# A change to a kernel

A Trainium2 kernel in raw Bass. Each change is traced through the code before it is run; then its result is given, and at the end why.

## The reference

~~~python
import numpy as np
import jax
import jax.numpy as jnp
def _softmax(x, axis=-1):
    return jax.nn.softmax(x, axis=axis)
def _gelu(x):
    return jax.nn.gelu(x, approximate=True)
def _silu(x):
    return jax.nn.silu(x)
def _sigmoid(x):
    return jax.nn.sigmoid(x)
def _layernorm(x, axis=-1, eps=1e-05):
    m = jnp.mean(x, axis=axis, keepdims=True)
    v = jnp.var(x, axis=axis, keepdims=True)
    return (x - m) / jnp.sqrt(v + eps)
def _scatter_add(tgt, idx, src, axis=0):
    return tgt.at[idx].add(src)
def _segment_sum(src, seg, n):
    return jax.ops.segment_sum(src, seg, n)
kernel_name = 'mk_adj_resnorm_d1_adj_r2_415a81'
def setup_inputs(seed: int=0):
    np.random.seed(seed)
    _w = jnp.asarray
    def _rec_inputs():
        import jax
        import jax.numpy as jnp
        _gk = jax.random.key(seed)
        x = 0.0002279 + 0.9999 * jax.random.normal(jax.random.fold_in(_gk, 1), (4096, 128), jnp.float32)
        _a = jax.random.bernoulli(jax.random.fold_in(_gk, 2), 0.00195312, (4096, 4096))
        _a = jnp.logical_or(_a, jnp.swapaxes(_a, -1, -2))
        _a = jnp.logical_or(_a, jnp.eye(4096, dtype=bool))
        adj = _a.astype(jnp.int32)
        return (x, adj)
    x, adj = _rec_inputs()
    def _L0_gnn_setup():
        import jax, jax.numpy as jnp
        import numpy as np
        N, D = (4096, 128)
        key = jax.random.key(seed)
        k1, k2, k3 = jax.random.split(key, 3)
        adj = jax.random.randint(k1, (N, N), 0, 2, dtype=jnp.int32)
        emb = jax.random.normal(k2, (N, D), dtype=jnp.float32)
        attn = jax.random.normal(k3, (2 * D, 1), dtype=jnp.float32)
        return {'adj': adj, 'emb': emb, 'attn': attn}
    _L0_gnn_all = _L0_gnn_setup()
    _L0_gnn_in = {k: v for k, v in _L0_gnn_all.items() if k in ('attn',)}
    del _L0_gnn_all
    return {'x': x, 'adj': adj, 'L0_gnn_attn': _L0_gnn_in['attn']}
def reference(x, adj, L0_gnn_attn):
    import jax
    import jax.numpy as jnp
    def _L0_gnn_ref(adj, emb, attn):
        import jax, jax.numpy as jnp
        import numpy as np
        N, D = (4096, 128)
        d = emb.shape[1]
        s_i = emb @ attn[:d]
        s_j = emb @ attn[d:]
        e = jax.nn.leaky_relu(s_i + s_j.T, negative_slope=0.2)
        neg_inf = jnp.float32(-1000000000.0)
        e = e + jnp.where(adj > 0, jnp.float32(0.0), neg_inf)
        alpha = jax.nn.softmax(e, axis=1)
        return alpha @ emb
    x = _layernorm(x + _L0_gnn_ref(adj, x, L0_gnn_attn), axis=-1)
    return x
_drawn_inputs = setup_inputs
def setup_inputs(seed=0):
    import zlib
    import numpy as np
    out = dict(_drawn_inputs(seed))
    spreads = {}
    factors = {}
    for name, (base, spread) in spreads.items():
        noise = np.random.default_rng([zlib.crc32(name.encode()), seed]).standard_normal(out[name].shape)
        drawn = base * np.exp(spread * noise) if base else spread * noise
        out[name] = jnp.asarray(drawn.astype(out[name].dtype))
    for name, factor in factors.items():
        out[name] = (out[name] * factor).astype(out[name].dtype)
    return out
~~~

## The kernel

This version passes the check below.

~~~python
import concourse.bass as bass
from concourse import mybir
from contextlib import ExitStack
def gat_kernel(nc: bass.Bass, x: bass.AP, adj: bass.AP, attn: bass.AP, out: bass.AP):
    fp32 = mybir.dt.float32
    i32 = mybir.dt.int32
    u8 = mybir.dt.uint8
    u32 = mybir.dt.uint32
    ALU = mybir.AluOpType
    ACT = mybir.ActivationFunctionType
    X = mybir.AxisListType.X
    P = 128
    N, D = x.shape
    D1 = D + 1
    PITCH = D + 2
    Q = 4
    B = 32
    K = 4
    F = 2
    QC = F * B * K
    STRIPE = Q * QC
    STRIPES = N // STRIPE
    SC = F * K
    CHUNKS = STRIPES * SC
    TILES = N // P
    T = 8
    ROWS = T * P
    BLOCKS = N // ROWS
    H = 2
    UROWS = ROWS // H
    G = UROWS // B
    UNITS = STRIPES * H
    ADJ_SLOTS = 4
    BYTE_SLOTS = 4
    W_SLOTS = 8
    TURN_AT = [4, 7]
    HALVED = 2
    HC = HALVED * SC
    FIRST_TURNS = {(0, 1, 4): (1, 0), (1, 0, 4): (1, 1), (1, 1, 3): (2, 0), (1, 1, 7): (2, 1)}
    LAST = 5
    GROUP = 2
    SLOPE = 0.2
    EPS = 1e-5
    NEG_INF = -1e9
    LEAST = 1e-37
    MOST = 1e28
    BANK = 512
    RB = N // BANK
    S_J_BY_ACT = 2
    S_I_BANK = [4, 5, 6, 0, 1, 2, 3, 7]
    WARM = 14
    adj_v = adj.rearrange("(u g a) (st q c) -> u st q a g c", g=G, a=B, q=Q, c=QC)
    xj_v = x.rearrange("(st q f b k) d -> q st b f (k d)", q=Q, f=F, b=B, k=K)
    xi_v = x.rearrange("(t p) d -> p t d", p=P)
    out_v = out.rearrange("(t p) d -> p t d", p=P)
    with ExitStack() as ctx:
        def sb(name, shape, dt):
            return ctx.enter_context(nc.sbuf_tensor(name, shape, dt))
        def sem(name):
            return ctx.enter_context(nc.semaphore(name))
        adj_in = sb("adj_in", [P, ADJ_SLOTS, G, QC], i32)
        mask_bytes = sb("mask_bytes", [P, BYTE_SLOTS, G, QC], u8)
        mask_t = sb("mask_t", [P, 2, F, ROWS, K], u8)
        weights = sb("weights", [P, W_SLOTS, ROWS], fp32)
        x_raw = sb("x_raw", [P, CHUNKS, D], fp32)
        xj = sb("xj", [P, CHUNKS, PITCH], fp32)
        q_row = sb("q_row", [P, N], fp32)
        prod = sb("prod", [P, CHUNKS, D], fp32)
        unused = sb("unused", [P, T, D], fp32)
        y = sb("y", [P, T, D], fp32)
        attn_i = sb("attn_i", [P, 1], fp32)
        attn_iw = sb("attn_iw", [P, P], fp32)
        attn_j = sb("attn_j", [P, D], fp32)
        ident = sb("ident", [P, P], fp32)
        ones = sb("ones", [P, P], fp32)
        s_j = sb("s_j", [P, CHUNKS], fp32)
        r_j = sb("r_j", [P, CHUNKS], fp32)
        d_j = sb("d_j", [P, CHUNKS], fp32)
        smax = sb("smax", [P, 2], fp32)
        shift = sb("shift", [P, 3], fp32)
        rden = sb("rden", [P, T], fp32)
        total = sb("total", [P, T], fp32)
        neg_mean = sb("neg_mean", [P, T], fp32)
        square_sum = sb("square_sum", [P, T], fp32)
        variance = sb("variance", [P, T], fp32)
        half = sb("half", [P, T], fp32)
        rstd = sb("rstd", [P, T], fp32)
        half_moments = sb("half_moments", [P, T, 6], fp32)
        moments = sb("moments", [P, T, 2], fp32)
        offset = sb("offset", [P, T], fp32)
        sig_bias = sb("sig_bias", [P, 1], fp32)
        worst = sb("worst", [P, T + 2], fp32)
        again = sb("again", [1, 1], i32)
        attn_col = sb("attn_col", [P, 1], fp32)
        attn_row = sb("attn_row", [P, D], fp32)
        s_i = sb("s_i", [P, TILES], fp32)
        neg_max = sb("neg_max", [P, 2], fp32)
        den = sb("den", [P, 2], fp32)
        deviation = sb("deviation", [P, 2], fp32)
        eps = sb("eps", [P, 1], fp32)
        xT_slot = W_SLOTS - N // ROWS
        xT = weights[:, xT_slot:, :].rearrange("p w i -> p (w i)")
        xi = prod
        rows = adj_in[:, :, :, :].rearrange("p s g c -> p s (g c)")
        adj_rows = rows[:, 0, :]
        scores = rows[:, 1, :].bitcast(fp32)
        leaky = rows[:, 2, :].bitcast(fp32)
        turned = rows[:, 3, :].bitcast(fp32)
        s_j_row = q_row
        banks = [ctx.enter_context(nc.psum_tensor(f"bank{i}", [P, BANK], fp32)) for i in range(8)]
        x_loaded = [sem(f"x_loaded{st}") for st in range(STRIPES)]
        attn_j_loaded = sem("attn_j_loaded")
        attn_loaded = sem("attn_loaded")
        first_half_loaded = sem("first_half_loaded")
        adj_loaded = [sem(f"adj_loaded{i}") for i in range(ADJ_SLOTS)]
        xi_loaded = sem("xi_loaded")
        y_free = sem("y_free")
        ident_zeroed = sem("ident_zeroed")
        consts_ready = sem("consts_ready")
        attn_wide = sem("attn_wide")
        xT_in_psum = sem("xT_in_psum")
        xT_ready = sem("xT_ready")
        s_i_in_psum = sem("s_i_in_psum")
        products_ready = sem("products_ready")
        s_j_ready = sem("s_j_ready")
        s_j_by_act_ready = sem("s_j_by_act_ready")
        first_bytes_ready = sem("first_bytes_ready")
        row_max_ready = sem("row_max_ready")
        max_turned = sem("max_turned")
        max_found = sem("max_found")
        max_spread = sem("max_spread")
        shift_ready = sem("shift_ready")
        factors_ready = sem("factors_ready")
        s_i_ready = sem("s_i_ready")
        q_ready = sem("q_ready")
        xj_scaled = sem("xj_scaled")
        bytes_ready = sem("bytes_ready")
        mask_ready = sem("mask_ready")
        weights_ready = sem("weights_ready")
        weights_used = sem("weights_used")
        tile_summed = sem("tile_summed")
        den_ready = sem("den_ready")
        rden_ready = sem("rden_ready")
        y_ready = sem("y_ready")
        total_ready = sem("total_ready")
        mean_ready = sem("mean_ready")
        squares_ready = sem("squares_ready")
        half_moments_ready = sem("half_moments_ready")
        moments_ready = sem("moments_ready")
        variance_ready = sem("variance_ready")
        rstd_ready = sem("rstd_ready")
        offset_ready = sem("offset_ready")
        out_ready = sem("out_ready")
        worst_ready = sem("worst_ready")
        worst_turned = sem("worst_turned")
        worst_found = sem("worst_found")
        again_ready = sem("again_ready")
        attn_again = sem("attn_again")
        wide_again = sem("wide_again")
        x_turned = sem("x_turned")
        x_turned_ready = sem("x_turned_ready")
        s_j_in_psum = sem("s_j_in_psum")
        s_j_row_ready = sem("s_j_row_ready")
        s_i_products = sem("s_i_products")
        adj_rows_free = sem("adj_rows_free")
        adj_rows_loaded = sem("adj_rows_loaded")
        score_step = sem("score_step")
        scores_ready = sem("scores_ready")
        probs_ready = sem("probs_ready")
        probs_turned = sem("probs_turned")
        turned_ready = sem("turned_ready")
        sum_ready = sem("sum_ready")
        row_step = sem("row_step")
        mean_again = sem("mean_again")
        squares_again = sem("squares_again")
        deviation_ready = sem("deviation_ready")
        scale_ready = sem("scale_ready")
        row_out_ready = sem("row_out_ready")
        row_stored = sem("row_stored")
        block = ctx.enter_context(nc.Block())
        @block.sync
        def _(sp):
            for st in range(STRIPES):
                for q in range(Q):
                    sp.dma_start(x_raw[B * q:B * (q + 1), st * SC:(st + 1) * SC, :].rearrange("b (f k) d -> b f (k d)", f=F),
                                 xj_v[q, st, :, :, :]).then_inc(x_loaded[st], 16)
            def load_unit(ib, u):
                for q in range(Q):
                    sp.dma_start(adj_in[B * q:B * (q + 1), u % ADJ_SLOTS, :, :],
                                 adj_v[bass.ds(ib * H + u % H, 1), u // H, q, :, :, :].rearrange("o a g c -> (o a) g c")
                                 ).then_inc(adj_loaded[u % ADJ_SLOTS], 16)
            for g, loaded in ((slice(0, G // 2), first_half_loaded), (slice(G // 2, G), adj_loaded[0])):
                for q in range(Q):
                    sp.dma_start(adj_in[B * q:B * (q + 1), 0, g, :], adj_v[0, 0, q, :, g, :]).then_inc(loaded, 16)
            for u in range(1, ADJ_SLOTS):
                load_unit(0, u)
            for u in range(ADJ_SLOTS, UNITS):
                if u == ADJ_SLOTS:
                    sp.wait_ge(first_bytes_ready, 2)
                else:
                    sp.wait_ge(bytes_ready, u - ADJ_SLOTS)
                load_unit(0, u)
            sp.wait_ge(row_max_ready, 1)
            sp.dma_start(xi[:, 0:T, :], xi_v[:, 0:T, :]).then_inc(y_free, 16)
            def load_block(ib):
                for u in range(UNITS):
                    sp.wait_ge(bytes_ready, ib * UNITS + (u - ADJ_SLOTS))
                    load_unit(ib, u)
            load_block(1)
            sp.dma_start(xi[:, T:, :], xi_v[:, T:, :]).then_inc(xi_loaded, 16)
            with sp.Fori(2, BLOCKS) as ib:
                load_block(ib)
            sp.wait_ge(again_ready, 1)
            with sp.If(sp.value_load(again[0:1, 0:1], min_val=0, max_val=1) > 0):
                sp.dma_start(attn_col[:], attn[D:2 * D, :]).then_inc(attn_again, 16)
                sp.dma_start(attn_row[:], attn[0:D, :].rearrange("d o -> o d").broadcast_to([P, D])).then_inc(attn_again, 16)
                with sp.Fori(0, TILES) as t:
                    sp.wait_ge(adj_rows_free, t + 1)
                    sp.dma_start(adj_rows, adj[bass.ds(t * P, P), :]).then_inc(adj_rows_loaded, 16)
        @block.gpsimd
        def _(pool):
            nc.gpsimd.memset(ident[:], 0.0).then_inc(ident_zeroed, 1)
            nc.gpsimd.memset(ones[:], 1.0)
            nc.gpsimd.memset(half[:], -0.5)
            nc.gpsimd.memset(sig_bias[:], -100.0)
            nc.gpsimd.memset(eps[:], EPS)
            nc.gpsimd.memset(worst[:], 0.0).then_inc(worst_ready, 1)
            pool.wait_ge(ident_zeroed, 1)
            nc.gpsimd.affine_select(out=ident[:], in_=ident[:], compare_op=ALU.not_equal, fill=1.0, base=0,
                                    pattern=[[-1, P]], channel_multiplier=1).then_inc(consts_ready, 1)
            pool.dma_start(attn_j[:], attn[D:2 * D, :].rearrange("d o -> o d").broadcast_to([P, D])
                           ).then_inc(attn_j_loaded, 16)
            pool.dma_start(attn_i[:], attn[0:D, :]).then_inc(attn_loaded, 16)
            def statistics(call, t0, n):
                g = slice(t0, t0 + n)
                pool.wait_ge(total_ready, call + 1)
                nc.gpsimd.tensor_scalar(neg_mean[:, g], total[:, g], -1.0 / D, 0.0,
                                        ALU.mult, ALU.add).then_inc(mean_ready, 1)
                pool.wait_ge(squares_ready, call + 1)
                nc.gpsimd.tensor_scalar(variance[:, g], square_sum[:, g], 1.0 / D, EPS,
                                        ALU.mult, ALU.add).then_inc(variance_ready, 1)
                pool.wait_ge(variance_ready, call + 1)
                nc.gpsimd.tensor_tensor(rstd[:, g], variance[:, g], half[:, g], ALU.pow).then_inc(rstd_ready, 1)
                pool.wait_ge(rstd_ready, call + 1)
                nc.gpsimd.tensor_tensor(offset[:, g], neg_mean[:, g], rstd[:, g], ALU.mult).then_inc(offset_ready, 1)
            for ib in range(BLOCKS - 1):
                statistics(ib, 0, T)
            half_n = half[:, 0:GROUP]
            for g in range(T // GROUP):
                v = slice(g * GROUP, (g + 1) * GROUP)
                pool.wait_ge(moments_ready, (g + 1) * GROUP)
                nc.gpsimd.tensor_scalar(variance[:, v], moments[:, v, 1], 1.0, EPS,
                                        ALU.mult, ALU.add)
                nc.gpsimd.tensor_scalar(neg_mean[:, v], moments[:, v, 0], -1.0, 0.0,
                                        ALU.mult, ALU.add).then_inc(variance_ready, 1)
                pool.wait_ge(variance_ready, BLOCKS + g)
                nc.gpsimd.tensor_tensor(rstd[:, v], variance[:, v], half_n, ALU.pow).then_inc(rstd_ready, 1)
                pool.wait_ge(rstd_ready, BLOCKS + g)
                nc.gpsimd.tensor_tensor(offset[:, v], neg_mean[:, v], rstd[:, v], ALU.mult).then_inc(offset_ready, 1)
        @block.scalar
        def _(act):
            for m in range(CHUNKS // K):
                act.wait_ge(xT_in_psum, m + 1)
                nc.scalar.copy(xT[:, m * BANK:(m + 1) * BANK], banks[m % 4][:, :]).then_inc(xT_ready, 1)
                if m == CHUNKS // K - F:
                    act.wait_ge(products_ready, S_J_BY_ACT + 1)
                    for s in range(SC):
                        c = S_J_BY_ACT * SC + s
                        last = nc.scalar.activation(unused[:, s, :], prod[:, c, :], ACT.Identity, accum_out=s_j[:, c:c + 1])
                    last.then_inc(s_j_by_act_ready, 1)
            act.wait_ge(shift_ready, 1)
            nc.scalar.activation(d_j[:], s_j[:], ACT.Exp, bias=shift[:, 1:2], scale=SLOPE).then_inc(factors_ready, 1)
            nc.scalar.activation(r_j[:], s_j[:], ACT.Exp, bias=shift[:, 0:1], scale=1 - SLOPE)
            nc.scalar.activation(xj[:, :, D], s_j[:], ACT.Exp, bias=shift[:, 1:2], scale=SLOPE)
            q_row_v = q_row[:, :].rearrange("p (st q f b k) -> p st f k q b", q=Q, f=F, b=B, k=K)
            def s_i_piece(rb):
                act.wait_ge(s_i_in_psum, rb + 1)
                nc.scalar.activation(q_row_v[:, rb // F, rb % F, :, :, :],
                                     banks[S_I_BANK[rb]][:, :].rearrange("p (k q b) -> p k q b", k=K, q=Q),
                                     ACT.Relu, bias=shift[:, 2:3]).then_inc(s_i_ready, 1)
            def q_factors(first, last):
                nc.scalar.activation(q_row[:, first:last], q_row[:, first:last], ACT.Exp,
                                     scale=SLOPE - 1).then_inc(q_ready, 1)
            for rb in range(ROWS // BANK):
                s_i_piece(rb)
            act.wait_ge(s_i_ready, ROWS // BANK)
            q_factors(0, UROWS)
            for rb in range(3, 7):
                s_i_piece(rb)
            q_factors(UROWS, ROWS)
            def to_bytes(ib, st, first=False):
                for h in range(H):
                    u = st * H + h
                    if first and u == 0:
                        continue
                    if first and u == 2:
                        s_i_piece(2)
                        s_i_piece(7)
                    act.wait_ge(adj_loaded[u % ADJ_SLOTS], 16 * Q * (ib * (UNITS // ADJ_SLOTS) + u // ADJ_SLOTS + 1))
                    if not first:
                        act.wait_ge(mask_ready, ib * UNITS + (u - BYTE_SLOTS + 1))
                    nc.scalar.activation(mask_bytes[:, u % BYTE_SLOTS, :, :], adj_in[:, u % ADJ_SLOTS, :, :],
                                         ACT.Sigmoid, bias=sig_bias[:], scale=200.0).then_inc(bytes_ready, 1)
            def sum_rows(call, ib, t0, n):
                act.wait_ge(y_ready, ib * T + (t0 + n))
                for t in range(t0, t0 + n):
                    last = nc.scalar.activation(unused[:, t, :], y[:, t, :], ACT.Identity, accum_out=total[:, t:t + 1])
                last.then_inc(total_ready, 1)
            def sum_squares(call, t0, n):
                act.wait_ge(mean_ready, call + 1)
                for t in range(t0, t0 + n):
                    last = nc.scalar.activation(unused[:, t, :], y[:, t, :], ACT.Square, bias=neg_mean[:, t:t + 1],
                                                accum_out=square_sum[:, t:t + 1])
                last.then_inc(squares_ready, 1)
            def normalise(call, ib, t0, n):
                act.wait_ge(offset_ready, call + 1)
                for t in range(t0, t0 + n):
                    last = nc.scalar.activation(y[:, t, :], y[:, t, :], ACT.Identity, bias=offset[:, t:t + 1],
                                                scale=rstd[:, t:t + 1])
                last.then_inc(out_ready, 1)
                act.wait_ge(out_ready, call + 1)
                act.wait_ge(xi_loaded, 16)
                act.dma_start(out_v[:, bass.ds(ib * T + t0, n), :], y[:, t0:t0 + n, :]).then_inc(y_free, 16)
            to_bytes(0, 0, first=True)
            to_bytes(0, 1, first=True)
            to_bytes(0, 2)
            act.wait_ge(s_i_ready, RB)
            q_factors(ROWS, N)
            to_bytes(0, 3)
            with act.Fori(1, BLOCKS) as ib:
                to_bytes(ib, 0)
                to_bytes(ib, 1)
                sum_rows(ib - 1, ib - 1, 0, T)
                to_bytes(ib, 2)
                sum_squares(ib - 1, 0, T)
                to_bytes(ib, 3)
                normalise(ib - 1, ib - 1, 0, T)
            ib = BLOCKS - 1
            for g in range(T // GROUP):
                normalise(ib + g, ib, g * GROUP, GROUP)
            act.wait_ge(y_free, 16 * (1 + ib + T // GROUP))
            act.wait_ge(again_ready, 1)
            with act.If(act.value_load(again[0:1, 0:1], min_val=0, max_val=1) > 0):
                for m in range(TILES // 4):
                    act.wait_ge(x_turned, m + 1)
                    nc.scalar.copy(turned[:, m * BANK:(m + 1) * BANK], banks[m % 4][:, :]).then_inc(x_turned_ready, 1)
                for rb in range(RB):
                    act.wait_ge(s_j_in_psum, rb + 1)
                    nc.scalar.copy(s_j_row[:, rb * BANK:(rb + 1) * BANK], banks[rb][:, :]).then_inc(s_j_row_ready, 1)
                with act.Fori(0, TILES) as t:
                    act.wait_ge(scores_ready, t + 1)
                    nc.scalar.activation(scores, scores, ACT.Exp, bias=neg_max[:, 1:2],
                                         accum_out=den[:, 0:1]).then_inc(probs_ready, 1)
                    for m in range(CHUNKS // 4):
                        act.wait_ge(probs_turned, t * (CHUNKS // 4) + (m + 1))
                        nc.scalar.copy(turned[:, m * BANK:(m + 1) * BANK], banks[m % 4][:, :]).then_inc(turned_ready, 1)
                    act.wait_ge(mean_again, t + 1)
                    nc.scalar.activation(unused[:, 0, :], y[:, 0, :], ACT.Square, bias=neg_mean[:, 0:1],
                                         accum_out=square_sum[:, 0:1]).then_inc(squares_again, 1)
                    act.wait_ge(squares_again, t + 1)
                    nc.scalar.activation(deviation[:, 0:1], square_sum[:, 0:1], ACT.Sqrt, bias=eps[:],
                                         scale=1.0 / D).then_inc(deviation_ready, 1)
                    act.wait_ge(scale_ready, t + 1)
                    nc.scalar.activation(y[:, 1, :], y[:, 0, :], ACT.Identity, bias=offset[:, 0:1],
                                         scale=deviation[:, 1:2]).then_inc(row_out_ready, 1)
                    act.wait_ge(row_out_ready, t + 1)
                    act.dma_start(out[bass.ds(t * P, P), :], y[:, 1, :]).then_inc(row_stored, 16)
                    act.wait_ge(row_stored, 16 * t + 16)
        @block.vector
        def _(dve):
            def sum_products(st):
                c = slice(st * SC, (st + 1) * SC)
                dve.wait_ge(products_ready, st + 1)
                nc.vector.reduce_sum(s_j[:, c], prod[:, c, :], X).then_inc(s_j_ready, 1)
            dve.wait_ge(attn_j_loaded, 16)
            for st in range(STRIPES):
                dve.wait_ge(x_loaded[st], 16 * Q)
                c = slice(st * SC, (st + 1) * SC)
                nc.vector.tensor_tensor(prod[:, c, :], x_raw[:, c, :], attn_j[:].unsqueeze(1).broadcast_to([P, SC, D]),
                                        ALU.mult).then_inc(products_ready, 1)
                if st == 0:
                    dve.wait_ge(attn_loaded, 16)
                    dve.wait_ge(consts_ready, 1)
                    nc.vector.tensor_scalar(attn_iw[:], ones[:], attn_i[:], None, ALU.mult).then_inc(attn_wide, 1)
                elif st - 1 != S_J_BY_ACT:
                    sum_products(st - 1)
            sum_products(STRIPES - 1)
            def first_bytes(half):
                g = slice(half * G // 2, (half + 1) * G // 2)
                dve.wait_ge(adj_loaded[0] if half else first_half_loaded, 16 * Q)
                nc.vector.tensor_scalar(mask_bytes[:, 0, g, :], adj_in[:, 0, g, :], 0.0, None,
                                        ALU.is_gt).then_inc(first_bytes_ready, 1)
            dve.wait_ge(s_j_ready, STRIPES - 1)
            dve.wait_ge(s_j_by_act_ready, 1)
            nc.vector.reduce_max(smax[:, 0:1], s_j[:], X).then_inc(row_max_ready, 1)
            first_bytes(0)
            dve.wait_ge(max_turned, 1)
            nc.vector.reduce_max(smax[0:1, 1:2], banks[7][0:1, 0:P], X).then_inc(max_found, 1)
            dve.wait_ge(max_spread, 1)
            nc.vector.tensor_scalar(shift[:, 0:1], banks[7][:, P:P + 1], SLOPE - 1, None, ALU.mult)
            nc.vector.tensor_scalar(shift[:, 1:2], banks[7][:, P:P + 1], -SLOPE, None, ALU.mult)
            nc.vector.tensor_copy(shift[:, 2:3], banks[7][:, P:P + 1]).then_inc(shift_ready, 1)
            def scale_xj(st):
                c = slice(st * SC, (st + 1) * SC)
                nc.vector.tensor_tensor(xj[:, c, 0:D], x_raw[:, c, :], d_j[:, c].unsqueeze(2).broadcast_to([P, SC, D]),
                                        ALU.mult).then_inc(xj_scaled, 1)
            def turn_unit(ib, st, h, first=False):
                u = st * H + h
                if first:
                    dve.wait_ge(first_bytes_ready, 2)
                else:
                    dve.wait_ge(bytes_ready, ib * UNITS + u)
                src = mask_bytes[:, u % BYTE_SLOTS, :, :].bitcast(u32).rearrange("p g (f w) -> p g f w", w=B)
                dst = mask_t[:, st % 2, :, :, :].rearrange("p f i k -> p f (i k)").bitcast(u32)
                nc.vector.transpose(dst[:, :, h * UROWS:(h + 1) * UROWS].rearrange("p f (g a) -> p g f a", a=B),
                                    src).then_inc(mask_ready, 1)
            def residual(ib, final=False):
                dve.wait_ge(y_free, 16 * ib + 16)
                def denominator(t):
                    if t < T - 1:
                        dve.wait_ge(tile_summed, ib * (T - 1) + (t + 1))
                    else:
                        dve.wait_ge(weights_used, ib * CHUNKS + CHUNKS)
                    nc.vector.tensor_scalar(rden[:, t:t + 1], banks[t][:, D:D1], LEAST, None, ALU.max).then_inc(den_ready, 1)
                def invert(t):
                    dve.wait_ge(den_ready, ib * T + (t + 1))
                    nc.vector.reciprocal(rden[:, t:t + 1], rden[:, t:t + 1]).then_inc(rden_ready, 1)
                def add_x(t):
                    dve.wait_ge(rden_ready, ib * T + (t + 1))
                    nc.vector.scalar_tensor_tensor(y[:, t, :], banks[t][:, 0:D], rden[:, t:t + 1],
                                                   xi[:, bass.ds(ib * T + t, 1), :].rearrange("p o d -> p (o d)"),
                                                   ALU.mult, ALU.add).then_inc(y_ready, 1)
                if final:
                    for t in range(T):
                        denominator(t)
                        invert(t)
                        add_x(t)
                        dve.wait_ge(y_ready, ib * T + (t + 1))
                        nc.vector.bn_stats(half_moments[:, t, :], y[:, t, :]).then_inc(half_moments_ready, 1)
                        dve.wait_ge(half_moments_ready, t + 1)
                        nc.vector.bn_aggr(moments[:, t, :], half_moments[:, t, :]).then_inc(moments_ready, 1)
                else:
                    for t in range(T + 1):
                        if t < T:
                            denominator(t)
                        if t >= 1:
                            add_x(t - 1)
                        if t < T:
                            invert(t)
                dve.wait_ge(worst_ready, ib + 1)
                nc.vector.tensor_tensor(worst[:, 0:T], worst[:, 0:T], rden[:], ALU.max).then_inc(worst_ready, 1)
            def weigh(ib, c, rows, first=False):
                if not first or c >= W_SLOTS:
                    dve.wait_ge(weights_used, ib * CHUNKS + (c - W_SLOTS + 1))
                nc.vector.scalar_tensor_tensor(
                    weights[:, c % W_SLOTS, rows], q_row[:, bass.ds(ib * ROWS + rows.start, rows.stop - rows.start)],
                    r_j[:, c:c + 1], mask_t[:, c // SC % 2, c % SC // K, rows, c % K],
                    ALU.max, ALU.mult).then_inc(weights_ready, 1)
            def stripe(ib, st, first=False, final=False):
                dve.wait_ge(mask_ready, ib * UNITS + (st + 1) * H)
                for s in range(SC):
                    c = st * SC + s
                    weigh(ib, c, slice(0, ROWS), first)
                    if s in TURN_AT and not (final and st == STRIPES - 1):
                        dve.wait_ge(weights_ready, ib * CHUNKS + (st * SC + HC))
                        if st + 1 < STRIPES:
                            turn_unit(ib, st + 1, TURN_AT.index(s))
                        else:
                            turn_unit(ib + 1, 0, TURN_AT.index(s))
                    if first and s == 2 and st + 1 < STRIPES:
                        scale_xj(st + 1)
                    if not first and c == W_SLOTS - LAST - 1:
                        residual(ib - 1)
            for st in range(HALVED):
                for h in range(H):
                    if st == 0:
                        if h == 0:
                            dve.wait_ge(factors_ready, 1)
                            scale_xj(0)
                            first_bytes(1)
                        turn_unit(0, 0, h, first=h == 0)
                        dve.wait_ge(q_ready, h + 1)
                    dve.wait_ge(mask_ready, st * H + h + 1)
                    for s in range(SC):
                        if st == 0 and h == 0 and s == xT_slot:
                            dve.wait_ge(s_i_in_psum, RB)
                        weigh(0, st * SC + s, slice(h * UROWS, (h + 1) * UROWS), first=True)
                        if h == 0 and s == SC // 2:
                            scale_xj(st + 1)
                        if (st, h, s) in FIRST_TURNS:
                            st1, h1 = FIRST_TURNS[st, h, s]
                            if st1 >= 2:
                                dve.wait_ge(weights_ready, 2 * (st1 - 1) * SC)
                            turn_unit(0, st1, h1)
            for st in range(HALVED, STRIPES):
                stripe(0, st, first=True)
            dve.wait_ge(q_ready, H + 1)
            with dve.Fori(1, BLOCKS - 1) as ib:
                for st in range(STRIPES):
                    stripe(ib, st)
            for st in range(STRIPES):
                stripe(BLOCKS - 1, st, final=True)
            residual(BLOCKS - 1, final=True)
            dve.wait_ge(worst_ready, BLOCKS + 1)
            nc.vector.reduce_max(worst[:, T:T + 1], worst[:, 0:T], X).then_inc(worst_found, 1)
            dve.wait_ge(worst_turned, 1)
            nc.vector.reduce_max(worst[0:1, T + 1:T + 2], banks[0][0:1, 0:P], X).then_inc(worst_found, 1)
            dve.wait_ge(worst_found, 2)
            nc.vector.tensor_scalar(again[:], worst[0:1, T + 1:T + 2], MOST, None, ALU.is_gt).then_inc(again_ready, 1)
            dve.wait_ge(again_ready, 1)
            with dve.If(dve.value_load(again[0:1, 0:1], min_val=0, max_val=1) > 0):
                dve.wait_ge(attn_again, 32)
                nc.vector.tensor_scalar(attn_iw[:], ones[:], attn_col[:], None, ALU.mult).then_inc(wide_again, 1)
                nc.vector.tensor_tensor(leaky.rearrange("p (t d) -> p t d", t=TILES), xi[:],
                                        attn_row[:].unsqueeze(1).broadcast_to([P, TILES, D]),
                                        ALU.mult).then_inc(s_i_products, 1)
                dve.wait_ge(s_i_products, 1)
                nc.vector.reduce_sum(s_i[:], leaky.rearrange("p (t d) -> p t d", t=TILES), X).then_inc(adj_rows_free, 1)
                dve.wait_ge(adj_rows_free, 1)
                dve.wait_ge(s_j_row_ready, RB)
                with dve.Fori(0, TILES) as t:
                    nc.vector.tensor_scalar(scores, s_j_row[:], s_i[:, bass.ds(t, 1)], None, ALU.add).then_inc(score_step, 1)
                    dve.wait_ge(score_step, t * 4 + 1)
                    nc.vector.scalar_tensor_tensor(leaky, scores, SLOPE, scores, ALU.mult, ALU.max).then_inc(score_step, 1)
                    dve.wait_ge(score_step, t * 4 + 2)
                    dve.wait_ge(adj_rows_loaded, 16 * t + 16)
                    nc.vector.tensor_scalar(scores, adj_rows, 0.0, NEG_INF, ALU.is_le, ALU.mult).then_inc(adj_rows_free, 1)
                    dve.wait_ge(adj_rows_free, t + 2)
                    nc.vector.tensor_tensor(scores, scores, leaky, ALU.add).then_inc(score_step, 1)
                    dve.wait_ge(score_step, t * 4 + 3)
                    nc.vector.reduce_max(neg_max[:, 0:1], scores, X).then_inc(score_step, 1)
                    dve.wait_ge(score_step, t * 4 + 4)
                    nc.vector.tensor_scalar(neg_max[:, 1:2], neg_max[:, 0:1], -1.0, None, ALU.mult).then_inc(scores_ready, 1)
                    dve.wait_ge(sum_ready, t + 1)
                    nc.vector.reciprocal(den[:, 1:2], den[:, 0:1]).then_inc(row_step, 1)
                    dve.wait_ge(row_step, t * 4 + 1)
                    nc.vector.scalar_tensor_tensor(y[:, 0, :], banks[4][:, 0:D], den[:, 1:2],
                                                   xi[:, bass.ds(t, 1), :].rearrange("p o d -> p (o d)"),
                                                   ALU.mult, ALU.add).then_inc(row_step, 1)
                    dve.wait_ge(row_step, t * 4 + 2)
                    nc.vector.reduce_sum(total[:, 0:1], y[:, 0, :], X).then_inc(row_step, 1)
                    dve.wait_ge(row_step, t * 4 + 3)
                    nc.vector.tensor_scalar(neg_mean[:, 0:1], total[:, 0:1], -1.0 / D, None, ALU.mult).then_inc(mean_again, 1)
                    dve.wait_ge(deviation_ready, t + 1)
                    nc.vector.reciprocal(deviation[:, 1:2], deviation[:, 0:1]).then_inc(row_step, 1)
                    dve.wait_ge(row_step, t * 4 + 4)
                    nc.vector.tensor_tensor(offset[:, 0:1], neg_mean[:, 0:1], deviation[:, 1:2],
                                            ALU.mult).then_inc(scale_ready, 1)
                    dve.wait_ge(row_stored, 16 * t + 16)
        @block.tensor
        def _(pe):
            pe.wait_ge(consts_ready, 1)
            for _ in range(WARM):
                nc.tensor.transpose(banks[7][:, 0:P], ident[:], ident[:])
            def turn_x(m):
                if m % F == 0:
                    pe.wait_ge(x_loaded[m // F], 16 * Q)
                if m >= 4:
                    pe.wait_ge(xT_ready, m - 3)
                for k in range(K):
                    last = nc.tensor.transpose(banks[m % 4][:, k * P:(k + 1) * P], x_raw[:, m * K + k, :], ident[:])
                last.then_inc(xT_in_psum, 1)
            def s_i_piece(rb):
                pe.wait_ge(attn_wide, 1)
                bank = S_I_BANK[rb]
                pe.wait_ge(xT_ready, max(rb + 1, bank + 5 if bank < 4 else 0))
                nc.tensor.matmul(banks[bank][:, :], attn_iw[:], xT[:, rb * BANK:(rb + 1) * BANK],
                                 start=True, stop=True).then_inc(s_i_in_psum, 1)
            for m in range(CHUNKS // K):
                turn_x(m)
                if m in (2, 4, 5):
                    s_i_piece((2, 4, 5).index(m))
            s_i_piece(3)
            pe.wait_ge(row_max_ready, 1)
            nc.tensor.transpose(banks[7][0:1, 0:P], smax[:, 0:1], ident[:]).then_inc(max_turned, 1)
            s_i_piece(4)
            pe.wait_ge(max_found, 1)
            nc.tensor.matmul(banks[7][:, P:P + 1], ones[0:1, :], smax[0:1, 1:2], start=True, stop=True).then_inc(max_spread, 1)
            s_i_piece(5)
            s_i_piece(6)
            pe.wait_ge(shift_ready, 1)
            s_i_piece(7)
            def product(c, t):
                return nc.tensor.matmul(banks[t][:, 0:D1], weights[:, c % W_SLOTS, t * P:(t + 1) * P],
                                        xj[:, c, 0:D1], start=(c == 0), stop=(c == CHUNKS - 1))
            def row_block(ib, first=False):
                for c in range(HC if first else 0, CHUNKS - LAST):
                    if first and c % SC == 0:
                        pe.wait_ge(xj_scaled, c // SC + 1)
                    pe.wait_ge(weights_ready, ib * CHUNKS + (HC + c + 1))
                    for t in range(T):
                        if c == 0:
                            pe.wait_ge(y_ready, (ib - 1) * T + (t + 1))
                        last = product(c, t)
                    last.then_inc(weights_used, 1)
                for t in range(T):
                    for c in range(CHUNKS - LAST, CHUNKS):
                        if t == 0:
                            pe.wait_ge(weights_ready, ib * CHUNKS + (HC + c + 1))
                        last = product(c, t)
                        if t == T - 1:
                            last.then_inc(weights_used, 1)
                    if t < T - 1:
                        last.then_inc(tile_summed, 1)
            for st in range(HALVED):
                pe.wait_ge(xj_scaled, st + 1)
                for h in range(H):
                    if st == 0:
                        pe.wait_ge(s_i_ready, RB if h else RB - 2)
                    for s in range(SC):
                        pe.wait_ge(weights_ready, (st * H + h) * SC + s + 1)
                        for t in range(h * T // H, (h + 1) * T // H):
                            last = product(st * SC + s, t)
                        if h == H - 1:
                            last.then_inc(weights_used, 1)
            row_block(0, first=True)
            with pe.Fori(1, BLOCKS) as ib:
                row_block(ib)
            pe.wait_ge(worst_found, 1)
            nc.tensor.transpose(banks[0][0:1, 0:P], worst[:, T:T + 1], ident[:]).then_inc(worst_turned, 1)
            pe.wait_ge(again_ready, 1)
            with pe.If(pe.value_load(again[0:1, 0:1], min_val=0, max_val=1) > 0):
                for m in range(TILES // 4):
                    if m >= 4:
                        pe.wait_ge(x_turned_ready, m - 3)
                    for k in range(4):
                        last = nc.tensor.transpose(banks[m % 4][:, k * P:(k + 1) * P], xi[:, m * 4 + k, :], ident[:])
                    last.then_inc(x_turned, 1)
                pe.wait_ge(x_turned_ready, TILES // 4)
                pe.wait_ge(wide_again, 1)
                for rb in range(RB):
                    nc.tensor.matmul(banks[rb][:, :], attn_iw[:], turned[:, rb * BANK:(rb + 1) * BANK],
                                     start=True, stop=True).then_inc(s_j_in_psum, 1)
                pe.wait_ge(s_j_row_ready, RB)
                with pe.Fori(0, TILES) as t:
                    pe.wait_ge(probs_ready, t + 1)
                    for m in range(CHUNKS // 4):
                        if m >= 4:
                            pe.wait_ge(turned_ready, t * (CHUNKS // 4) + (m - 3))
                        for k in range(4):
                            c = m * 4 + k
                            last = nc.tensor.transpose(banks[m % 4][:, k * P:(k + 1) * P],
                                                       scores[:, c * P:(c + 1) * P], ident[:])
                        last.then_inc(probs_turned, 1)
                    pe.wait_ge(turned_ready, t * (CHUNKS // 4) + CHUNKS // 4)
                    for c in range(CHUNKS):
                        last = nc.tensor.matmul(banks[4][:, 0:D], turned[:, c * P:(c + 1) * P], xi[:, c, :],
                                                start=(c == 0), stop=(c == CHUNKS - 1))
                    last.then_inc(sum_ready, 1)
_INS = ['x', 'adj', 'L0_gnn_attn']
def kernel(**inputs):
    import numpy as _np
    import concourse.bacc as _bacc
    from concourse import mybir as _mybir
    from concourse.bass_utils import run_bass_kernel_spmd as _run
    nc = _bacc.Bacc("TRN2", target_bir_lowering=False, num_devices=1)
    arrays, args = {}, []
    for name in _INS:
        a = _np.ascontiguousarray(inputs[name])
        arrays[f"in_{name}_dram"] = a
        args.append(nc.dram_tensor(f"in_{name}_dram", a.shape, _mybir.dt.from_np(a.dtype), kind="ExternalInput").ap())
    args.append(nc.dram_tensor("out_0_dram", (4096, 128), _mybir.dt.float32, kind="ExternalOutput").ap())
    gat_kernel(nc, *args)
    r = _run(nc, [arrays], core_ids=[0])
    return r.results[0]["out_0_dram"]
~~~

## The check

Each version is built for the chip and then run in the instruction-level simulator with its race detector on. The run must end, and the outputs must be finite and agree with the reference within bounds. A version can fail by a data race, a semaphore race, a deadlock, NaN or inf, wrong values, a read of memory that it has not written, or a refusal by the build. The simulator fills memory that was never written with NaN and refuses most reads of bytes that still belong to an earlier tile.

## Change 1, to the kernel above

~~~diff
--- before.py
+++ after.py
@@ -46,7 +46,7 @@
     MOST = 1e28
     BANK = 512
     RB = N // BANK
-    S_J_BY_ACT = 2
+    S_J_BY_ACT = 1
     S_I_BANK = [4, 5, 6, 0, 1, 2, 3, 7]
     WARM = 14
     adj_v = adj.rearrange("(u g a) (st q c) -> u st q a g c", g=G, a=B, q=Q, c=QC)
@@ -133,6 +133,7 @@
         factors_ready = sem("factors_ready")
         s_i_ready = sem("s_i_ready")
         q_ready = sem("q_ready")
+        first_xj_scaled = sem("first_xj_scaled")
         xj_scaled = sem("xj_scaled")
         bytes_ready = sem("bytes_ready")
         mask_ready = sem("mask_ready")
@@ -262,7 +263,7 @@
             for m in range(CHUNKS // K):
                 act.wait_ge(xT_in_psum, m + 1)
                 nc.scalar.copy(xT[:, m * BANK:(m + 1) * BANK], banks[m % 4][:, :]).then_inc(xT_ready, 1)
-                if m == CHUNKS // K - F:
+                if m == 2:
                     act.wait_ge(products_ready, S_J_BY_ACT + 1)
                     for s in range(SC):
                         c = S_J_BY_ACT * SC + s
@@ -288,6 +289,10 @@
             for rb in range(3, 7):
                 s_i_piece(rb)
             q_factors(UROWS, ROWS)
+            def scale_xj(st):
+                for c in range(st * SC, (st + 1) * SC):
+                    last = nc.scalar.activation(xj[:, c, 0:D], x_raw[:, c, :], ACT.Copy, scale=d_j[:, c:c + 1])
+                last.then_inc(xj_scaled, 1)
             def to_bytes(ib, st, first=False):
                 for h in range(H):
                     u = st * H + h
@@ -301,6 +306,8 @@
                         act.wait_ge(mask_ready, ib * UNITS + (u - BYTE_SLOTS + 1))
                     nc.scalar.activation(mask_bytes[:, u % BYTE_SLOTS, :, :], adj_in[:, u % ADJ_SLOTS, :, :],
                                          ACT.Sigmoid, bias=sig_bias[:], scale=200.0).then_inc(bytes_ready, 1)
+                    if first and 2 <= u < 2 + STRIPES - 1:
+                        scale_xj(u - 1)
             def sum_rows(call, ib, t0, n):
                 act.wait_ge(y_ready, ib * T + (t0 + n))
                 for t in range(t0, t0 + n):
@@ -323,7 +330,7 @@
                 act.dma_start(out_v[:, bass.ds(ib * T + t0, n), :], y[:, t0:t0 + n, :]).then_inc(y_free, 16)
             to_bytes(0, 0, first=True)
             to_bytes(0, 1, first=True)
-            to_bytes(0, 2)
+            to_bytes(0, 2, first=True)
             act.wait_ge(s_i_ready, RB)
             q_factors(ROWS, N)
             to_bytes(0, 3)
@@ -393,27 +400,29 @@
             dve.wait_ge(s_j_ready, STRIPES - 1)
             dve.wait_ge(s_j_by_act_ready, 1)
             nc.vector.reduce_max(smax[:, 0:1], s_j[:], X).then_inc(row_max_ready, 1)
-            first_bytes(0)
             dve.wait_ge(max_turned, 1)
             nc.vector.reduce_max(smax[0:1, 1:2], banks[7][0:1, 0:P], X).then_inc(max_found, 1)
             dve.wait_ge(max_spread, 1)
             nc.vector.tensor_scalar(shift[:, 0:1], banks[7][:, P:P + 1], SLOPE - 1, None, ALU.mult)
             nc.vector.tensor_scalar(shift[:, 1:2], banks[7][:, P:P + 1], -SLOPE, None, ALU.mult)
             nc.vector.tensor_copy(shift[:, 2:3], banks[7][:, P:P + 1]).then_inc(shift_ready, 1)
-            def scale_xj(st):
-                c = slice(st * SC, (st + 1) * SC)
-                nc.vector.tensor_tensor(xj[:, c, 0:D], x_raw[:, c, :], d_j[:, c].unsqueeze(2).broadcast_to([P, SC, D]),
-                                        ALU.mult).then_inc(xj_scaled, 1)
-            def turn_unit(ib, st, h, first=False):
-                u = st * H + h
-                if first:
-                    dve.wait_ge(first_bytes_ready, 2)
-                else:
-                    dve.wait_ge(bytes_ready, ib * UNITS + u)
-                src = mask_bytes[:, u % BYTE_SLOTS, :, :].bitcast(u32).rearrange("p g (f w) -> p g f w", w=B)
+            first_bytes(0)
+            dve.wait_ge(factors_ready, 1)
+            nc.vector.tensor_tensor(xj[:, 0:SC, 0:D], x_raw[:, 0:SC, :], d_j[:, 0:SC].unsqueeze(2).broadcast_to([P, SC, D]),
+                                    ALU.mult).then_inc(first_xj_scaled, 1)
+            def turn(st, h, groups):
+                src = mask_bytes[:, (st * H + h) % BYTE_SLOTS, :, :].bitcast(u32).rearrange("p g (f w) -> p g f w", w=B)
                 dst = mask_t[:, st % 2, :, :, :].rearrange("p f i k -> p f (i k)").bitcast(u32)
-                nc.vector.transpose(dst[:, :, h * UROWS:(h + 1) * UROWS].rearrange("p f (g a) -> p g f a", a=B),
-                                    src).then_inc(mask_ready, 1)
+                dst = dst[:, :, h * UROWS:(h + 1) * UROWS].rearrange("p f (g a) -> p g f a", a=B)
+                return nc.vector.transpose(dst[:, groups, :, :], src[:, groups, :, :])
+            def turn_unit(ib, st, h):
+                dve.wait_ge(bytes_ready, ib * UNITS + (st * H + h))
+                turn(st, h, slice(0, G)).then_inc(mask_ready, 1)
+            dve.wait_ge(first_bytes_ready, 1)
+            turn(0, 0, slice(0, G // 2))
+            first_bytes(1)
+            dve.wait_ge(first_bytes_ready, 2)
+            turn(0, 0, slice(G // 2, G)).then_inc(mask_ready, 1)
             def residual(ib, final=False):
                 dve.wait_ge(y_free, 16 * ib + 16)
                 def denominator(t):
@@ -467,26 +476,19 @@
                             turn_unit(ib, st + 1, TURN_AT.index(s))
                         else:
                             turn_unit(ib + 1, 0, TURN_AT.index(s))
-                    if first and s == 2 and st + 1 < STRIPES:
-                        scale_xj(st + 1)
                     if not first and c == W_SLOTS - LAST - 1:
                         residual(ib - 1)
             for st in range(HALVED):
                 for h in range(H):
                     if st == 0:
-                        if h == 0:
-                            dve.wait_ge(factors_ready, 1)
-                            scale_xj(0)
-                            first_bytes(1)
-                        turn_unit(0, 0, h, first=h == 0)
+                        if h == 1:
+                            turn_unit(0, 0, h)
                         dve.wait_ge(q_ready, h + 1)
                     dve.wait_ge(mask_ready, st * H + h + 1)
                     for s in range(SC):
                         if st == 0 and h == 0 and s == xT_slot:
                             dve.wait_ge(s_i_in_psum, RB)
                         weigh(0, st * SC + s, slice(h * UROWS, (h + 1) * UROWS), first=True)
-                        if h == 0 and s == SC // 2:
-                            scale_xj(st + 1)
                         if (st, h, s) in FIRST_TURNS:
                             st1, h1 = FIRST_TURNS[st, h, s]
                             if st1 >= 2:
@@ -603,7 +605,10 @@
                     if t < T - 1:
                         last.then_inc(tile_summed, 1)
             for st in range(HALVED):
-                pe.wait_ge(xj_scaled, st + 1)
+                if st == 0:
+                    pe.wait_ge(first_xj_scaled, 1)
+                else:
+                    pe.wait_ge(xj_scaled, st)
                 for h in range(H):
                     if st == 0:
                         pe.wait_ge(s_i_ready, RB if h else RB - 2)
~~~

### Trace

1. The hunks in order, with F=2, B=32, K=4, QC=256, STRIPES=4, SC=8, CHUNKS=32, T=8, BLOCKS=4, H=2, UROWS=512, G=16, UNITS=8, HC=16.
- `S_J_BY_ACT` goes 2 → 1: s_j columns and prod chunks 8..15.
- New semaphore `first_xj_scaled`.
- The ACT sums move from m == 6 to m == 2.
- New ACT `scale_xj`: xj, x_raw, d_j, `xj_scaled`.
- `to_bytes` calls it for u = 2, 3, 4 when `first`.
- `to_bytes(0, 2)` becomes `first=True`: mask_bytes slots 0 and 1.
- DVE: `first_bytes(0)` moves after the shift; stripe 0 of xj increments `first_xj_scaled`; the turn of unit 0 is split in halves.
- DVE `scale_xj` calls are removed from `stripe` and the first loops.
- PE: the first loop waits on `first_xj_scaled` for st 0 and `xj_scaled` ≥ st for st 1.

2. Does the changed sum assignment balance? `elif st - 1 != S_J_BY_ACT` now skips stripe 1, so DVE sums stripes 0, 2, 3: `s_j_ready` reaches 3, the wait is `STRIPES - 1` = 3. ACT writes s_j[8:16] and gives `s_j_by_act_ready` 1. Count closes.

3. Does the earlier ACT wait stall anything? At m == 2 ACT waits `products_ready` ≥ 2. DVE produces stripes 0 and 1 after `x_loaded`, `attn_j_loaded`, `attn_loaded` and `consts_ready`, none from ACT. PE keeps to `xT_ready` ≥ m - 3 meanwhile. No cycle. The later load of xi[:, 0:8], which aliases prod chunks 0..7, waits for `row_max_ready`, and that follows both sums. Closed.

4. Operands of the new ACT scaling: `xj[:, c, 0:D]` from `x_raw[:, c, :]`, both SBUF fp32 [128,128], with `scale=d_j[:, c:c + 1]`, a per-partition pointer, which the Trainium skill's ScalarE page allows. Who wrote d_j? ACT's own Exp, before the s_i pieces; `act.wait_ge(s_i_ready, ROWS // BANK)` afterwards waits for later ACT instructions in a strict FIFO. x_raw reached ACT transitively: PE waited on every `x_loaded` before `xT_in_psum` 8, and ACT waited on that. Column D is disjoint from 0:D. No fault here.

5. The split turn of unit 0. `first_bytes(0)` gives `first_bytes_ready` 1, then `turn(0, 0, slice(0, G // 2))` covers groups 0..7; `first_bytes(1)` gives 2, and the second turn covers 8..15 and gives `mask_ready` 1. dst after rearrangement is [128, 16, 2, 32] and src [128, 16, 2, 32]; halves are [128, 8, 2, 32] on both sides. The bytes are written before each read with a wait. `mask_ready` for the unit is still one increment, so later counts hold.

6. The changed call `to_bytes(0, 2, first=True)`. The guarded line is:
`if not first: act.wait_ge(mask_ready, ib * UNITS + (u - BYTE_SLOTS + 1))`.
Before, u = 4 waited for `mask_ready` ≥ 1 and u = 5 for ≥ 2, because units 4 and 5 overwrite mask_bytes slots 0 and 1 (u % 4). Both waits are gone. Does another chain replace them?

7. For u = 4, ACT waits `adj_loaded[0]` ≥ 16*4*2 = 128: 64 from the second half of unit 0, 64 from `load_unit(0, 4)`. SP issues that load after `first_bytes_ready` ≥ 2. On DVE that increment belongs to `first_bytes(1)`, and the second turn, which reads mask_bytes[:, 0, 8:16], comes after it: `dve.wait_ge(first_bytes_ready, 2)` then `turn(0, 0, slice(G // 2, G))`. So the chain ends before the read.

8. Other ACT waits before u = 4: `s_i_in_psum` up to 8 for `s_i_piece(7)`. PE's piece 7 waits `shift_ready`, which DVE raises before even `first_bytes(0)`. Units 1, 2, 3 wait only on their adjacency DMAs, which were issued at the start. `scale_xj(1)` and `scale_xj(2)` wait on nothing. Nothing after the second turn on DVE reaches ACT. The Sigmoid write of slot 0 and the transpose read of slot 0 are unordered; DVE and ACT are separate instruction streams that meet only through semaphores, as the Trainium skill's overview states.

9. For u = 5, ACT waits `adj_loaded[1]` ≥ 128; SP issues load 5 after `bytes_ready` ≥ 1. The slot 1 reader is `turn_unit(0, 0, 1)`, which waits for the same `bytes_ready` ≥ 1 and comes after the eight weighs of h = 0. Nothing orders its read before the new Sigmoid. A second unordered pair. Unit 6 and 7 keep `mask_ready` ≥ 3 and 4 through `to_bytes(0, 3)`.

10. Counts of `xj_scaled`. `if first and 2 <= u < 2 + STRIPES - 1` gives u = 2, 3, 4, so `scale_xj(1)`, `(2)`, `(3)`: three increments in all. DVE gives none now. PE's first loop waits `first_xj_scaled` 1, then `xj_scaled` 1: met.

11. `row_block(0, first=True)` is untouched: `pe.wait_ge(xj_scaled, c // SC + 1)` at c % 8 == 0. It runs c = 16 .. 26. At c = 16 the wait is 3, met late but met. At c = 24 it is 4, and the semaphore stops at 3. PE stays there for good; then `weights_used` stops, DVE stops at a weigh that needs a freed slot, and the run cannot end.

12. Order of the two findings. The u = 4 Sigmoid precedes `scale_xj(3)` on ACT, and PE needs that third increment to pass c = 16. So both conflicting accesses on slot 0 have been executed before PE can reach c = 24.

13. Weighing: both faults lie on every schedule. The write of mask_bytes slot 0 by unit 4 against the turn of unit 0 is unordered, though in time the turn probably comes first, so values would likely survive. The missing fourth increment of `xj_scaled` is a certain hang, later. With the race detector on, the unordered write should be reported first; the hang is the alternative if the detector lets that pair through. The forecast is a data race.

Verdict before the run: it fails with a data race (chance of passing: 2 in 100).

### Result

The version failed with a data race.

~~~text
RaceCondition: Single-core race (core 0)
WRITE(mask_bytes) without proper synchronization with prior op READ(mask_bytes) which is DVE instruction #18, but this WRITE is only synchronized with DVE instructions through #17.
Prior Instruction I-805 : DVE StreamTranspose wait:S[first_bytes_ready]>=2 out=[dt.uint32@mask_t_set+256:[[4096, 128], [32, 8], [1024, 2], [1, 32]]] in=[dt.uint32@mask_bytes_set+512:[[4096, 128], [1, 512]]]  update:S[mask_ready]++1
Current Instruction I-517 : ACT Activation wait:S[adj_loaded0]>=128 out=[dt.uint8@mask_bytes_set:[[16384, 128], [1, 4096]]] in=[dt.int32@adj_in_set:[[16384, 128], [1, 4096]], dt.float32@sig_bias_set:[[1, 128], [1, 1]], 200, 0] func=ActivationFunctionType.Sigmoid  update:S[bytes_ready]++1
~~~

## Trying a fix

Steps 6 to 8: ACT I-517, the unit 4 Sigmoid, waits `adj_loaded0` >= 128, covering DVE through #17 only; I-805, transpose #18, raises `mask_ready` to 1, unwaited. Step 9 gives unit 5's same slip. Step 11's PE wait for a fourth `xj_scaled` is mended too.

~~~diff
--- before.py
+++ after.py
@@ -303,5 +303,5 @@
                         s_i_piece(7)
                     act.wait_ge(adj_loaded[u % ADJ_SLOTS], 16 * Q * (ib * (UNITS // ADJ_SLOTS) + u // ADJ_SLOTS + 1))
-                    if not first:
+                    if not first or u >= BYTE_SLOTS:
                         act.wait_ge(mask_ready, ib * UNITS + (u - BYTE_SLOTS + 1))
                     nc.scalar.activation(mask_bytes[:, u % BYTE_SLOTS, :, :], adj_in[:, u % ADJ_SLOTS, :, :],
@@ -589,5 +589,5 @@
                 for c in range(HC if first else 0, CHUNKS - LAST):
                     if first and c % SC == 0:
-                        pe.wait_ge(xj_scaled, c // SC + 1)
+                            pe.wait_ge(xj_scaled, c // SC)
                     pe.wait_ge(weights_ready, ib * CHUNKS + (HC + c + 1))
                     for t in range(T):
~~~

Units 4 and 5 wait for `mask_ready` 1 and 2, which DVE raises after reading slots 0 and 1. Those turns need only `bytes_ready` 1, the first `q_ready` and `s_i_in_psum` 8, all due before unit 4, so no cycle appears. PE waits for `xj_scaled` 2 and 3 at c = 16 and 24, and ACT gives three. The residual risk is a later conflict that the first stop hid; the counts recounted here close, so a pass is likely. Chance of passing: 92 in 100.

The patched version passed the check.

The run confirms both hunks together; neither ran alone, and the patched version was not run on a chip. It cures the fault and keeps the change; only the early Sigmoids of units 4 and 5 are given up. In place of the first hunk, calling `to_bytes(0, 2)` without `first` and `scale_xj(3)` separately should also do; that was not run. "Need only" is false: DVE also waits for `factors_ready` 1 and `adj_loaded[0]` 64, both due before unit 4.

## Why change 1 failed

The rule: a write that reuses a buffer slot whose last reader is on another engine has to be ordered, by its own wait or through a chain of waits, after that reader has finished. A chain that ends one instruction before that reader does not do.

The Trainium skill's overview gives the ground: engines run in parallel, order comes only from semaphores, and unsynced access is a real hazard. In the passing kernel `to_bytes(0, 2)` left `first` false, so `mask_ready` guarded the slots. Change 1 drops that guard, so a chip that runs it is exposed, although timing may favour the transpose on slot 0 (not run).

The trace in hindsight. The forecast of a data race was right, and steps 6 to 8 decided it.

The failing run settles which fault is met first. It stopped before two findings could show: the slot 1 pair of step 9, and the hang of step 11. Both rest on the code, not on a run of their own.

The patched version has neither. `mask_ready` ≥ 2 covers slot 1, and `pe.wait_ge(xj_scaled, c // SC)` asks for 2 at c = 16 and 3 at c = 24.

To carry over. When a call gains a flag for one new effect, check every other branch on that flag, here the slot-reuse wait, and follow what is left of the chain to the slot's last reader. When a semaphore's first increment moves to another name, recount every wait on the old one.
